# Fused cross-attention and layer norm in raw Bass: the final output tiles' normalisation on the Vector engine

A Trainium2 kernel in raw Bass, reviewed for correctness before it was run.

## The reference

~~~python
import numpy as np
import jax
import jax.numpy as jnp
def _softmax(x, axis=-1):
    return jax.nn.softmax(x, axis=axis)
def _gelu(x):
    return jax.nn.gelu(x, approximate=True)
def _silu(x):
    return jax.nn.silu(x)
def _sigmoid(x):
    return jax.nn.sigmoid(x)
def _layernorm(x, axis=-1, eps=1e-05):
    m = jnp.mean(x, axis=axis, keepdims=True)
    v = jnp.var(x, axis=axis, keepdims=True)
    return (x - m) / jnp.sqrt(v + eps)
def _scatter_add(tgt, idx, src, axis=0):
    return tgt.at[idx].add(src)
def _segment_sum(src, seg, n):
    return jax.ops.segment_sum(src, seg, n)
kernel_name = 'mk_xattn_seq_d1_seqx_r2_13e2b8'
def setup_inputs(seed: int=0):
    np.random.seed(seed)
    _w = jnp.asarray
    def _rec_inputs():
        import jax
        import jax.numpy as jnp
        _rk = jax.random.key(seed)
        x = -0.0002928 + 1 * jax.random.normal(jax.random.fold_in(_rk, 1), (8, 1024, 512), jnp.float32)
        _lenS = 1024 - jax.random.randint(jax.random.fold_in(_rk, 7), (8,), 0, max(1, 1024 // 4) + 1, jnp.int32)
        _lenS2 = 64 - jax.random.randint(jax.random.fold_in(_rk, 8), (8,), 0, max(1, 64 // 4) + 1, jnp.int32)
        _ctx_1024P = jax.random.normal(jax.random.fold_in(_rk, 11), (8, 16, 512), jnp.float32)
        _ctx_1024c = jax.random.dirichlet(jax.random.fold_in(_rk, 511), 0.3 * jnp.ones((16,), jnp.float32), (8, 64))
        _ctx_1024t = jnp.einsum('bsk,bkd->bsd', _ctx_1024c, _ctx_1024P)
        _ctx_1024t = _ctx_1024t * jax.lax.rsqrt(jnp.mean(jnp.square(_ctx_1024t)) + 1e-12) * 0.953939
        ctx_1024 = -1.39393e-06 + 0.999914 * (_ctx_1024t + 0.3 * jax.random.normal(jax.random.fold_in(_rk, 611), (8, 64, 512), jnp.float32))
        return (x, ctx_1024)
    x, ctx_1024 = _rec_inputs()
    def _L0_xattn_setup():
        import jax, jax.numpy as jnp
        import numpy as np
        D_MODEL = 512
        NUM_HEADS = 16
        D_K = D_MODEL // NUM_HEADS
        LN_EPS = 1e-05
        key = jax.random.key(seed)
        ks = jax.random.split(key, 9)
        B, S = (2, 1024)
        scale = 1.0 / np.sqrt(D_MODEL)
        return {'query': jax.random.normal(ks[0], (B, S, D_MODEL), jnp.float32), 'key': jax.random.normal(ks[1], (B, S, D_MODEL), jnp.float32), 'value': jax.random.normal(ks[2], (B, S, D_MODEL), jnp.float32), 'w_q': jax.random.normal(ks[3], (D_MODEL, D_MODEL), jnp.float32) * scale, 'w_k': jax.random.normal(ks[4], (D_MODEL, D_MODEL), jnp.float32) * scale, 'w_v': jax.random.normal(ks[5], (D_MODEL, D_MODEL), jnp.float32) * scale, 'w_o': jax.random.normal(ks[6], (D_MODEL, D_MODEL), jnp.float32) * scale, 'b_o': jnp.zeros((D_MODEL,), jnp.float32), 'ln_gamma': jnp.ones((D_MODEL,), jnp.float32), 'ln_beta': jnp.zeros((D_MODEL,), jnp.float32)}
    _L0_xattn_all = _L0_xattn_setup()
    _L0_xattn_in = {k: v for k, v in _L0_xattn_all.items() if k in ('w_q', 'w_k', 'w_v', 'w_o', 'b_o', 'ln_gamma', 'ln_beta')}
    del _L0_xattn_all
    return {'x': x, 'ctx_1024': ctx_1024, 'L0_xattn_w_q': _L0_xattn_in['w_q'], 'L0_xattn_w_k': _L0_xattn_in['w_k'], 'L0_xattn_w_v': _L0_xattn_in['w_v'], 'L0_xattn_w_o': _L0_xattn_in['w_o'], 'L0_xattn_b_o': _L0_xattn_in['b_o'], 'L0_xattn_ln_gamma': _L0_xattn_in['ln_gamma'], 'L0_xattn_ln_beta': _L0_xattn_in['ln_beta']}
def reference(x, ctx_1024, L0_xattn_w_q, L0_xattn_w_k, L0_xattn_w_v, L0_xattn_w_o, L0_xattn_b_o, L0_xattn_ln_gamma, L0_xattn_ln_beta):
    import jax
    import jax.numpy as jnp
    def _L0_xattn_ref(query, key, value, w_q, w_k, w_v, w_o, b_o, ln_gamma, ln_beta):
        import jax, jax.numpy as jnp
        import numpy as np
        D_MODEL = 512
        NUM_HEADS = 16
        D_K = D_MODEL // NUM_HEADS
        LN_EPS = 1e-05
        B, S, _ = query.shape
        Q = (query @ w_q.T).reshape(B, S, NUM_HEADS, D_K).transpose(0, 2, 1, 3)
        K = (key @ w_k.T).reshape(B, -1, NUM_HEADS, D_K).transpose(0, 2, 1, 3)
        V = (value @ w_v.T).reshape(B, -1, NUM_HEADS, D_K).transpose(0, 2, 1, 3)
        scores = jnp.einsum('bhqd,bhkd->bhqk', Q, K) / np.sqrt(D_K)
        attn = jax.nn.softmax(scores, axis=-1)
        ctx = jnp.einsum('bhqk,bhkd->bhqd', attn, V)
        ctx = ctx.transpose(0, 2, 1, 3).reshape(B, S, D_MODEL)
        out = ctx @ w_o.T + b_o
        x = out + query
        mu = jnp.mean(x, axis=-1, keepdims=True)
        var = jnp.mean(jnp.square(x - mu), axis=-1, keepdims=True)
        return (x - mu) * jax.lax.rsqrt(var + LN_EPS) * ln_gamma + ln_beta
    x = _L0_xattn_ref(x, ctx_1024, ctx_1024, L0_xattn_w_q, L0_xattn_w_k, L0_xattn_w_v, L0_xattn_w_o, L0_xattn_b_o, L0_xattn_ln_gamma, L0_xattn_ln_beta)
    return x
_drawn_inputs = setup_inputs
def setup_inputs(seed=0):
    import zlib
    import numpy as np
    out = dict(_drawn_inputs(seed))
    spreads = {'L0_xattn_b_o': (0.0, 0.1),
     'L0_xattn_ln_gamma': (1.0, 0.2),
     'L0_xattn_ln_beta': (0.0, 0.1)}
    factors = {}
    for name, (base, spread) in spreads.items():
        noise = np.random.default_rng([zlib.crc32(name.encode()), seed]).standard_normal(out[name].shape)
        drawn = base * np.exp(spread * noise) if base else spread * noise
        out[name] = jnp.asarray(drawn.astype(out[name].dtype))
    for name, factor in factors.items():
        out[name] = (out[name] * factor).astype(out[name].dtype)
    return out
~~~

## The kernel before

This version passed the check below.

~~~python
from collections import namedtuple
from contextlib import ExitStack
import concourse.bass as bass
from concourse import mybir
Step = namedtuple("Step", "c odd batch split stage1 stage2 output next_keys next_values")
def cross_attention_kernel(nc, xT, x, ctxT, wqT, wkT, wvT, woT, b_o, gamma, beta, out):
    fp32, fp32r = mybir.dt.float32, mybir.dt.float32r
    ALU, ACT, AX = mybir.AluOpType, mybir.ActivationFunctionType, mybir.AxisListType
    P = 128
    DM, ROWS = xT.shape
    CTX_ROWS = ctxT.shape[1]
    BATCHES, HEADS = 8, 16
    KEYS = CTX_ROWS // BATCHES
    DK = DM // HEADS
    KT = DM // P
    CHUNK = 512
    CHUNKS = ROWS // CHUNK
    G = KT
    HG = HEADS // G
    PAIRS = HG // 2
    UNITS = 2
    UH = UNITS * HG
    TILES = CHUNKS * G
    LAST = 2
    SCALE = float(DK) ** -0.5
    EPS = 1e-5
    assert CHUNKS == 2 * BATCHES and G == CHUNK // P and 2 * KEYS == P and KT * P == DM
    def step_of(c, odd, batch, whole=False):
        if whole:
            return Step(c, odd, batch, True, True, True, True, not odd, odd)
        return Step(c, odd, batch, 0 <= c + 2 < CHUNKS, 0 <= c + 1 < CHUNKS, 0 <= c < CHUNKS,
                    0 <= c - 1 < CHUNKS, not odd and 0 <= batch + 1 < BATCHES, odd and 0 <= batch < BATCHES)
    def all_slots(slot):
        def quarters(eng_step, before):
            for g in range(G):
                slot(eng_step, g, before if g == 0 else eng_step, (g - 1) % G)
        return quarters
    def all_steps(eng, slot):
        quarters = all_slots(slot)
        def fixed(c):
            return step_of(c, c % 2, (c + 1) // 2)
        for c in range(-2, 3):
            quarters(fixed(c), fixed(c - 1))
        with eng.Fori(1, BATCHES - 2) as i:
            even, odd = step_of(2 * i, 0, i, whole=True), step_of(2 * i + 1, 1, i + 1, whole=True)
            quarters(odd, even)
            quarters(step_of(2 * i + 2, 0, i + 1, whole=True), odd)
        for c in range(CHUNKS - 3, CHUNKS + 1):
            quarters(fixed(c), fixed(c - 1))
        slot(fixed(CHUNKS + 1), 0, fixed(CHUNKS), G - 1)
    def last_tile(st, g):
        return isinstance(st.c, int) and st.c == CHUNKS and g >= G - LAST
    def wait(eng, sem, value):
        if not isinstance(value, int) or value > 0:
            eng.wait_ge(sem, value)
    xT_v = xT.rearrange("(k p) n -> k p n", p=P)
    ctxT_v, wqT_v, wkT_v, wvT_v, woT_v = (
        a.rearrange("(k p) n -> k p n", p=P) for a in (ctxT, wqT, wkT, wvT, woT))
    with ExitStack() as ctx:
        def sb(name, shape, dt, stack=ctx):
            return stack.enter_context(nc.sbuf_tensor(name, shape, dt))
        def sem(name):
            return ctx.enter_context(nc.semaphore(name))
        wq_hi, wq_lo = sb("wq_hi", [P, KT, DM], fp32r), sb("wq_lo", [P, KT, DM], fp32r)
        wo_hi, wo_lo = sb("wo_hi", [P, KT, DM], fp32r), sb("wo_lo", [P, KT, DM], fp32r)
        keys_hi, keys_lo = sb("keys_hi", [P, G, CTX_ROWS], fp32r), sb("keys_lo", [P, G, CTX_ROWS], fp32r)
        values = sb("values", [P, BATCHES, HEADS // 2, DK], fp32)
        kbd_hi, kbd_lo = sb("kbd_hi", [P, G, HG * KEYS], fp32r), sb("kbd_lo", [P, G, HG * KEYS], fp32r)
        vbd_hi, vbd_lo = sb("vbd_hi", [P, G, PAIRS * P], fp32r), sb("vbd_lo", [P, G, PAIRS * P], fp32r)
        bias_row, gamma_row, beta_row = (sb(n, [P, DM], fp32) for n in ("bias_row", "gamma_row", "beta_row"))
        ident = sb("ident", [P, P], fp32)
        minus_half = sb("minus_half", [P, 1], fp32)
        xT_raw = sb("xT_raw", [P, KT, CHUNK], fp32)
        x_hi, x_lo = sb("x_hi", [P, 2, KT, CHUNK], fp32r), sb("x_lo", [P, 2, KT, CHUNK], fp32r)
        q_hi, q_lo = sb("q_hi", [P, 2, CHUNK], fp32r), sb("q_lo", [P, 2, CHUNK], fp32r)
        shifted = sb("shifted", [P, UNITS, CHUNK], fp32)
        row_max, row_sum, row_inv = (sb(n, [P, UNITS, UH], fp32) for n in ("row_max", "row_sum", "row_inv"))
        pT_hi, pT_lo = sb("pT_hi", [P, PAIRS, CHUNK], fp32r), sb("pT_lo", [P, PAIRS, CHUNK], fp32r)
        x_raw = sb("x_raw", [P, 2, DM], fp32)
        stats = sb("stats", [P, 2, 6], fp32)
        mean_var = sb("mean_var", [P, 2, 2], fp32)
        neg_mean, var_eps, rstd, shift = (sb(n, [P, 2], fp32) for n in ("neg_mean", "var_eps", "rstd", "shift"))
        with ExitStack() as first:
            wk_raw, wq_raw, ctx_raw, wv_raw, wo_raw = (
                sb(n, [P, KT, DM], fp32, first) for n in ("wk_raw", "wq_raw", "ctx_raw", "wv_raw", "wo_raw"))
        c_hi, c_lo = [None, None], [None, None]
        for odd in range(2):
            c_hi[odd] = sb(f"c_hi{odd}", [P, G, CHUNK], fp32r)
            c_lo[odd] = sb(f"c_lo{odd}", [P, G, CHUNK], fp32r)
        z = sb("z", [P, 2, DM], fp32)
        y = sb("y", [P, 2, DM], fp32)
        probs = sb("probs", [P, G, G, HG * KEYS], fp32)
        psum = {n: ctx.enter_context(nc.psum_tensor(n, [P, 512], fp32))
                for n in ("ps_q0", "ps_q1", "ps_s0", "ps_s1", "ps_t0", "ps_t1", "ps_c", "ps_o")}
        ps_q = [psum["ps_q0"], psum["ps_q1"]]
        ps_s = [psum["ps_s0"], psum["ps_s1"]]
        ps_t = [psum["ps_t0"], psum["ps_t1"]]
        ps_c, ps_o = psum["ps_c"], psum["ps_o"]
        ps_k = [ps_q[0], ps_q[1], ps_s[0], ps_s[1]]
        ps_v = [ps_t[0], ps_t[1], ps_o, ps_o]
        def output_bank(c, g):
            return ps_s[0] if isinstance(c, int) and c >= CHUNKS - 1 and g % 2 else ps_o
        ctx_loaded, wk_loaded, wv_loaded, wq_loaded, wo_loaded = (
            [sem(f"{n}_loaded{k}") for k in range(KT)] for n in ("ctx", "wk", "wv", "wq", "wo"))
        rows_loaded = sem("rows_loaded")
        xT_loaded = [sem(f"xT_loaded{k}") for k in range(KT)]
        x_loaded = [sem(f"x_loaded{s}") for s in range(2)]
        y_stored = [sem(f"y_stored{s}") for s in range(2)]
        blocks_zeroed, ident_zeroed, ident_done = sem("blocks_zeroed"), sem("ident_zeroed"), sem("ident_done")
        keys_product, keys_hi_done, keys_lo_done = sem("keys_product"), sem("keys_hi_done"), sem("keys_lo_done")
        values_product, values_done = sem("values_product"), sem("values_done")
        wq_hi_done, wq_lo_done, wo_hi_done, wo_lo_done = (
            sem(n) for n in ("wq_hi_done", "wq_lo_done", "wo_hi_done", "wo_lo_done"))
        x_hi_done, x_lo_done = sem("x_hi_done"), sem("x_lo_done")
        q_product, q_hi_done, q_lo_done = sem("q_product"), sem("q_hi_done"), sem("q_lo_done")
        kbd_done, vbd_hi_done, vbd_lo_done = sem("kbd_done"), sem("vbd_hi_done"), sem("vbd_lo_done")
        scores_done, max_done, shifted_done, exp_done = (
            sem(n) for n in ("scores_done", "max_done", "shifted_done", "exp_done"))
        sum_done, inv_done, probs_done = sem("sum_done"), sem("inv_done"), sem("probs_done")
        pT_done, pT_hi_done, pT_lo_done = sem("pT_done"), sem("pT_hi_done"), sem("pT_lo_done")
        c_product, c_hi_done, c_lo_done = sem("c_product"), sem("c_hi_done"), sem("c_lo_done")
        o_product, biased_done, z_done = sem("o_product"), sem("biased_done"), sem("z_done")
        stats_done, mean_var_done, moments_done = sem("stats_done"), sem("mean_var_done"), sem("moments_done")
        rstd_done, shift_done, normed_done, scaled_done, y_done = (
            sem(n) for n in ("rstd_done", "shift_done", "normed_done", "scaled_done", "y_done"))
        last_scaled_done, last_y_done = sem("last_scaled_done"), sem("last_y_done")
        def value_blocks(t, half, g):
            return t[64 * half:64 * half + 64, g, :].rearrange("p (x c) -> p x c", c=64)[
                :, 0:4:3, DK * half:DK * half + DK]
        block = ctx.enter_context(nc.Block())
        @block.sync
        def _(sp):
            for k in range(KT):
                sp.dma_start(ctx_raw[:, k, :], ctxT_v[k, :, :]).then_inc(ctx_loaded[k], 16)
            for k in range(KT):
                sp.dma_start(xT_raw[:, k, :], xT_v[k, :, 0:CHUNK]).then_inc(xT_loaded[k], 16)
            for k in range(KT):
                sp.dma_start(wv_raw[:, k, :], wvT_v[k, :, :]).then_inc(wv_loaded[k], 16)
            for row, src in ((bias_row, b_o), (gamma_row, gamma), (beta_row, beta)):
                sp.dma_start(row[:, :], src.partition_broadcast(P)).then_inc(rows_loaded, 16)
            for s in range(2):
                sp.dma_start(x_raw[:, s, :], x[s * P:(s + 1) * P, :]).then_inc(x_loaded[s], 16)
            for k in range(KT):
                sp.dma_start(wo_raw[:, k, :], woT_v[k, :, :]).then_inc(wo_loaded[k], 16)
            def slot(st, g, before, gb):
                c = st.c
                tile = 4 * (c - 1) + g
                if (st.output or before.output) and (not isinstance(c, int) or 1 < tile < TILES - LAST + 2):
                    wait(sp, y_done, tile - 1)
                    sp.dma_start(out[bass.ds(P * (tile - 2), P), :], y[:, g % 2, :]).then_inc(y_stored[g % 2], 16)
                if st.output and (not isinstance(c, int) or tile + 2 < TILES):
                    wait(sp, biased_done, tile + 1)
                    sp.dma_start(x_raw[:, g % 2, :], x[bass.ds(P * (tile + 2), P), :]
                                 ).then_inc(x_loaded[g % 2], 16)
                if st.split and (not isinstance(c, int) or c + 3 < CHUNKS):
                    wait(sp, x_lo_done, 4 * (c + 2) + g + 1)
                    sp.dma_start(xT_raw[:, g, :], xT_v[g, :, bass.ds(CHUNK * (c + 3), CHUNK)]
                                 ).then_inc(xT_loaded[g], 16)
            all_steps(sp, slot)
            for n in range(LAST):
                sp.wait_ge(last_y_done, n + 1)
                tile = TILES - LAST + n
                sp.dma_start(out[P * tile:P * (tile + 1), :], y[:, tile % 2, :]).then_inc(y_stored[tile % 2], 16)
            for s in range(2):
                sp.wait_ge(y_stored[s], 16 * TILES // 2)
        @block.tensor
        def _(pe):
            for g in range(G):
                for k in range(KT):
                    if g == 0:
                        pe.wait_ge(wk_loaded[k], 16)
                        pe.wait_ge(ctx_loaded[k], 16)
                    mm = nc.tensor.matmul(ps_k[g][:, :], wk_raw[:, k, g * P:(g + 1) * P], ctx_raw[:, k, :],
                                          start=(k == 0), stop=(k == KT - 1))
                mm.then_inc(keys_product, 1)
            def project_values(first, count):
                for b2, k in (divmod(n, KT) for n in range(first, first + count)):
                    if b2 == 3 and k == 0:
                        pe.wait_ge(values_done, 3)
                    pe.wait_ge(wv_loaded[k], 16)
                    mm = nc.tensor.matmul(ps_v[b2][:, :], ctx_raw[:, k, b2 * P:(b2 + 1) * P], wv_raw[:, k, :],
                                          start=(k == 0), stop=(k == KT - 1))
                    if k == KT - 1:
                        mm.then_inc(values_product, 1)
            def three_passes(dst, pairs):
                last = len(pairs) * 3 - 1
                n = 0
                for (l_hi, l_lo), (r_hi, r_lo) in pairs:
                    for lhs, rhs in ((l_lo, r_hi), (l_hi, r_lo), (l_hi, r_hi)):
                        mm = nc.tensor.matmul(dst, lhs, rhs, start=(n == 0), stop=(n == last))
                        n += 1
                return mm
            def slot(st, g, before, gb):
                c = st.c
                if st.stage1:
                    n = 4 * (c + 1) + g
                    par = 1 - st.odd
                    if g == 0:
                        wait(pe, x_lo_done, n + 4)
                        if isinstance(c, int) and c == -1:
                            pe.wait_ge(wq_lo_done, KT)
                    if isinstance(c, int) and c == -1:
                        pe.wait_ge(keys_lo_done, g + 1)
                    wait(pe, q_lo_done, n - 1)
                    three_passes(ps_q[g % 2][:, :], [
                        ((wq_hi[:, k, g * P:(g + 1) * P], wq_lo[:, k, g * P:(g + 1) * P]),
                         (x_hi[:, par, k, :], x_lo[:, par, k, :])) for k in range(KT)]).then_inc(q_product, 1)
                if isinstance(c, int) and c == -1:
                    project_values(2 * g, 2)
                if st.stage2:
                    n = 8 * c + 2 * g
                    wait(pe, probs_done, n + 2)
                    if isinstance(c, int) and c == 0 and g == 0:
                        pe.wait_ge(ident_done, 1)
                        pe.wait_ge(values_done, 2)
                    for pair in range(PAIRS):
                        wait(pe, pT_lo_done, n + pair - 1)
                        for t in range(G):
                            mm = nc.tensor.transpose(ps_t[pair][:, t * P:(t + 1) * P],
                                                     probs[:, g, t, pair * P:(pair + 1) * P], ident[:, :])
                        mm.then_inc(pT_done, 1)
                if isinstance(c, int) and c == 0:
                    project_values(8 + 2 * g, 1)
                if st.output:
                    n = 4 * (c - 1) + g
                    par = 1 - st.odd
                    if g == 0:
                        wait(pe, c_lo_done, n + 4)
                        if isinstance(c, int) and c == 1:
                            pe.wait_ge(wo_lo_done, KT)
                    if isinstance(c, int) and c == 1 and g == 0:
                        pe.wait_ge(values_done, 4)
                    if isinstance(c, int) and c >= CHUNKS - 1 and (c, g) != (CHUNKS - 1, 0):
                        pe.wait_ge(z_done, n - 1)
                        pe.wait_ge(shifted_done, 8 * CHUNKS)
                    else:
                        wait(pe, z_done, n)
                    three_passes(output_bank(c, g)[:, :], [
                        ((c_hi[par][:, k, g * P:(g + 1) * P], c_lo[par][:, k, g * P:(g + 1) * P]),
                         (wo_hi[:, k, :], wo_lo[:, k, :])) for k in range(KT)]).then_inc(o_product, 1)
                if st.stage1:
                    n = 4 * (c + 1) + g
                    wait(pe, q_lo_done, n + 1)
                    if st.odd:
                        wait(pe, kbd_done, 4 * st.batch + g + 1)
                    for u in range(UNITS):
                        wait(pe, shifted_done, 2 * n + u - 1)
                        for t in range(2):
                            rows = slice((2 * u + t) * P, (2 * u + t + 1) * P)
                            mm = three_passes(ps_s[u][:, t * 256:(t + 1) * 256], [
                                ((q_hi[:, g % 2, rows], q_lo[:, g % 2, rows]),
                                 (kbd_hi[:, g, :], kbd_lo[:, g, :]))])
                        mm.then_inc(scores_done, 1)
                if isinstance(c, int) and c == 0:
                    project_values(9 + 2 * g, 1)
                if st.stage2:
                    n = 4 * c + g
                    wait(pe, pT_lo_done, 2 * n + 2)
                    wait(pe, c_lo_done, n)
                    if not st.odd:
                        wait(pe, vbd_lo_done, 4 * st.batch + g + 1)
                    three_passes(ps_c[:, :], [
                        ((vbd_hi[:, g, pair * P:(pair + 1) * P], vbd_lo[:, g, pair * P:(pair + 1) * P]),
                         (pT_hi[:, pair, :], pT_lo[:, pair, :])) for pair in range(PAIRS)]).then_inc(c_product, 1)
            all_steps(pe, slot)
        @block.scalar
        def _(act):
            def to_hi(dst, src):
                return nc.scalar.activation(dst, src, ACT.Copy)
            for k in range(KT):
                act.dma_start(wk_raw[:, k, :], wkT_v[k, :, :]).then_inc(wk_loaded[k], 16)
            for k in range(KT):
                act.dma_start(wq_raw[:, k, :], wqT_v[k, :, :]).then_inc(wq_loaded[k], 16)
            for k in range(KT):
                act.wait_ge(wq_loaded[k], 16)
                to_hi(wq_hi[:, k, :], wq_raw[:, k, :]).then_inc(wq_hi_done, 1)
            def enter_values(batch, c, g):
                wait(act, c_product, 4 * c + g + 1)
                if isinstance(c, int) and c == -1:
                    act.wait_ge(values_done, 1)
                for half in range(2):
                    src = values[64 * half:64 * half + 64, bass.ds(batch, 1), PAIRS * g:PAIRS * (g + 1), :]
                    last = to_hi(value_blocks(vbd_hi, half, g), src.rearrange("p b r d -> p (b r) d"))
                last.then_inc(vbd_hi_done, 1)
            def exponentials(before, gb, u):
                n = 8 * (before.c + 1) + 2 * gb
                if u == 0:
                    wait(act, pT_done, n - 6)
                wait(act, shifted_done, n + u + 1)
                nc.scalar.activation(
                    probs[:, gb, 2 * u:2 * u + 2, :],
                    shifted[:, u, :].rearrange("p (t n) -> p t n", t=2),
                    ACT.Exp, scale=SCALE).then_inc(exp_done, 1)
            def slot(st, g, before, gb):
                c, cb = st.c, before.c
                if before.stage2:
                    if gb == 0:
                        wait(act, o_product, 4 * (cb - 1))
                    wait(act, c_product, 4 * cb + gb + 1)
                    to_hi(c_hi[before.odd][:, gb, :], ps_c[:, :]).then_inc(c_hi_done, 1)
                if st.split:
                    wait(act, xT_loaded[g], 16 * (c + 3))
                    if g == 0:
                        wait(act, q_product, 4 * c + 4)
                    to_hi(x_hi[:, st.odd, g, :], xT_raw[:, g, :]).then_inc(x_hi_done, 1)
                if isinstance(c, int) and c == -2:
                    act.wait_ge(keys_product, g + 1)
                    to_hi(keys_hi[:, g, :], ps_k[g][:, :]).then_inc(keys_hi_done, 1)
                if before.stage1:
                    exponentials(before, gb, 0)
                if st.stage1:
                    n = 4 * (c + 1) + g
                    wait(act, scores_done, 2 * (n - 1))
                    wait(act, q_product, n + 1)
                    to_hi(q_hi[:, g % 2, :], ps_q[g % 2][:, :]).then_inc(q_hi_done, 1)
                if before.stage1:
                    exponentials(before, gb, 1)
                if st.stage2:
                    wait(act, c_product, 4 * c + g)
                    for pair in range(PAIRS):
                        wait(act, pT_done, 8 * c + 2 * g + pair + 1)
                        to_hi(pT_hi[:, pair, :], ps_t[pair][:, :]).then_inc(pT_hi_done, 1)
                if before.output and not last_tile(before, gb):
                    n = 4 * (cb - 1) + gb
                    s = gb % 2
                    wait(act, shift_done, n + 1)
                    wait(act, y_stored[s], 16 * (2 * (cb - 1) + gb // 2))
                    nc.scalar.activation(y[:, s, :], z[:, s, :], ACT.Identity, bias=shift[:, s:s + 1],
                                         scale=rstd[:, s:s + 1]).then_inc(normed_done, 1)
                if before.next_keys:
                    wait(act, scores_done, 8 * (cb + 1) + 2 * gb + 2)
                    if isinstance(cb, int) and cb == -2:
                        act.wait_ge(keys_lo_done, gb + 1)
                        act.wait_ge(blocks_zeroed, 4)
                    for whole, bd in ((keys_hi, kbd_hi), (keys_lo, kbd_lo)):
                        for j in range(HG):
                            rows = slice(DK * j, DK * j + DK)
                            last = to_hi(bd[rows, gb, KEYS * j:KEYS * (j + 1)],
                                         whole[rows, gb, bass.ds(KEYS * (before.batch + 1), KEYS)].bitcast(fp32))
                    last.then_inc(kbd_done, 1)
                if isinstance(c, int) and c in (-1, 0) and g % 2:
                    b2 = 2 * (c + 1) + g // 2
                    act.wait_ge(values_product, b2 + 1)
                    for b in range(2):
                        for half in range(2):
                            src = ps_v[b2][KEYS * b:KEYS * (b + 1), :].rearrange(
                                "p (r h d) -> p r h d", h=2, d=DK)[:, :, half, :]
                            last = nc.scalar.activation(
                                values[64 * half:64 * half + 64, 2 * b2 + b, :, :], src, ACT.Copy)
                    last.then_inc(values_done, 1)
                if before.next_values:
                    enter_values(before.batch, cb, gb)
                if isinstance(c, int) and c == 0:
                    act.wait_ge(wo_loaded[g], 16)
                    to_hi(wo_hi[:, g, :], wo_raw[:, g, :]).then_inc(wo_hi_done, 1)
            all_steps(act, slot)
        @block.vector
        def _(dve):
            def to_lo(dst, whole, hi):
                return nc.vector.tensor_tensor(dst, whole, hi.bitcast(fp32), ALU.subtract)
            for t in (kbd_hi, kbd_lo, vbd_hi, vbd_lo):
                nc.vector.memset(t[:, :, :].bitcast(fp32), 0.0).then_inc(blocks_zeroed, 1)
            for k in range(KT):
                dve.wait_ge(wq_hi_done, k + 1)
                to_lo(wq_lo[:, k, :], wq_raw[:, k, :], wq_hi[:, k, :]).then_inc(wq_lo_done, 1)
            def enter_values(batch, g):
                dve.wait_ge(vbd_hi_done, 4 * batch + g + 1)
                for half in range(2):
                    src = values[64 * half:64 * half + 64, bass.ds(batch, 1), PAIRS * g:PAIRS * (g + 1), :]
                    last = to_lo(value_blocks(vbd_lo, half, g), src.rearrange("p b r d -> p (b r) d"),
                                 value_blocks(vbd_hi, half, g))
                last.then_inc(vbd_lo_done, 1)
            def maximum(before, gb, u):
                dve.wait_ge(scores_done, 8 * (before.c + 1) + 2 * gb + u + 1)
                nc.vector.tensor_reduce(row_max[:, u, :], ps_s[u][:, :].rearrange("p (h k) -> p h k", k=KEYS),
                                        axis=AX.X, op=ALU.max).then_inc(max_done, 1)
            def less_maximum(before, gb, u):
                n = 8 * (before.c + 1) + 2 * gb + u
                dve.wait_ge(max_done, n + 1)
                wait(dve, exp_done, n - 1)
                nc.vector.tensor_tensor(
                    shifted[:, u, :].rearrange("p (h k) -> p h k", k=KEYS),
                    ps_s[u][:, :].rearrange("p (h k) -> p h k", k=KEYS),
                    row_max[:, u, :].unsqueeze(2).to_broadcast([P, UH, KEYS]),
                    ALU.subtract).then_inc(shifted_done, 1)
            def exp_sum(before, gb, u):
                dve.wait_ge(exp_done, 8 * (before.c + 1) + 2 * gb + u + 1)
                nc.vector.tensor_reduce(
                    row_sum[:, u, :].rearrange("p (t h) -> p t h", t=2),
                    probs[:, gb, 2 * u:2 * u + 2, :].rearrange("p t (h k) -> p t h k", k=KEYS),
                    axis=AX.X, op=ALU.add).then_inc(sum_done, 1)
            def slot(st, g, before, gb):
                c, cb = st.c, before.c
                if isinstance(c, int) and c == -2:
                    dve.wait_ge(keys_hi_done, g + 1)
                    to_lo(keys_lo[:, g, :], ps_k[g][:, :], keys_hi[:, g, :]).then_inc(keys_lo_done, 1)
                if before.stage1:
                    maximum(before, gb, 0)
                if before.output:
                    dve.wait_ge(stats_done, 4 * (cb - 1) + gb + 1)
                if before.stage1:
                    maximum(before, gb, 1)
                if before.output:
                    nc.vector.bn_aggr(mean_var[:, gb % 2, :], stats[:, gb % 2, :]).then_inc(mean_var_done, 1)
                if before.stage1:
                    less_maximum(before, gb, 0)
                    less_maximum(before, gb, 1)
                if before.output:
                    s = gb % 2
                    dve.wait_ge(mean_var_done, 4 * (cb - 1) + gb + 1)
                    nc.vector.tensor_scalar(var_eps[:, s:s + 1], mean_var[:, s, 1:2], EPS, None, ALU.add)
                    nc.vector.tensor_scalar(neg_mean[:, s:s + 1], mean_var[:, s, 0:1], -1.0, None,
                                            ALU.mult).then_inc(moments_done, 1)
                if last_tile(before, gb):
                    s = gb % 2
                    n = gb - (G - LAST)
                    dve.wait_ge(y_stored[s], 16 * (TILES // 2 - 1))
                    nc.vector.scalar_tensor_tensor(out=y[:, s, :], in0=z[:, s, :], scalar=mean_var[:, s, 0:1],
                                                   in1=gamma_row[:, :], op0=ALU.subtract, op1=ALU.mult
                                                   ).then_inc(last_scaled_done, 1)
                    dve.wait_ge(last_scaled_done, n + 1)
                    dve.wait_ge(rstd_done, TILES - LAST + n + 1)
                    nc.vector.scalar_tensor_tensor(out=y[:, s, :], in0=y[:, s, :], scalar=rstd[:, s:s + 1],
                                                   in1=beta_row[:, :], op0=ALU.mult, op1=ALU.add
                                                   ).then_inc(last_y_done, 1)
                if before.stage2:
                    dve.wait_ge(c_hi_done, 4 * cb + gb + 1)
                    to_lo(c_lo[before.odd][:, gb, :], ps_c[:, :], c_hi[before.odd][:, gb, :]).then_inc(c_lo_done, 1)
                if before.stage1:
                    exp_sum(before, gb, 0)
                if st.stage1:
                    dve.wait_ge(q_hi_done, 4 * (c + 1) + g + 1)
                    to_lo(q_lo[:, g % 2, :], ps_q[g % 2][:, :], q_hi[:, g % 2, :]).then_inc(q_lo_done, 1)
                if before.stage1:
                    exp_sum(before, gb, 1)
                if st.stage2:
                    dve.wait_ge(pT_hi_done, 8 * c + 2 * g + 1)
                    to_lo(pT_lo[:, 0, :], ps_t[0][:, :], pT_hi[:, 0, :]).then_inc(pT_lo_done, 1)
                if before.stage1:
                    n = 8 * (cb + 1) + 2 * gb
                    dve.wait_ge(sum_done, n + 2)
                    wait(dve, probs_done, n)
                    nc.vector.reciprocal(row_inv[:, :, :], row_sum[:, :, :]).then_inc(inv_done, 1)
                if st.stage2:
                    dve.wait_ge(pT_hi_done, 8 * c + 2 * g + 2)
                    to_lo(pT_lo[:, 1, :], ps_t[1][:, :], pT_hi[:, 1, :]).then_inc(pT_lo_done, 1)
                if before.next_values:
                    enter_values(before.batch, gb)
                if st.output:
                    n = 4 * (c - 1) + g
                    s = g % 2
                    dve.wait_ge(o_product, n + 1)
                    dve.wait_ge(biased_done, n + 1)
                    nc.vector.tensor_tensor(z[:, s, :], output_bank(c, g)[:, :], z[:, s, :], ALU.add).then_inc(z_done, 1)
                    dve.wait_ge(z_done, n + 1)
                    nc.vector.bn_stats(stats[:, s, :], z[:, s, :]).then_inc(stats_done, 1)
                if isinstance(c, int) and c == 0:
                    dve.wait_ge(wo_hi_done, g + 1)
                    to_lo(wo_lo[:, g, :], wo_raw[:, g, :], wo_hi[:, g, :]).then_inc(wo_lo_done, 1)
            all_steps(dve, slot)
        @block.gpsimd
        def _(pool):
            nc.gpsimd.memset(minus_half[:, :], -0.5)
            nc.gpsimd.memset(ident[:, :], 0.0).then_inc(ident_zeroed, 1)
            pool.wait_ge(ident_zeroed, 1)
            nc.gpsimd.affine_select(out=ident[:, :], in_=ident[:, :], compare_op=ALU.not_equal, fill=1.0,
                                    base=0, pattern=[[-1, P]], channel_multiplier=1).then_inc(ident_done, 1)
            pool.wait_ge(ident_done, 1)
            def slot(st, g, before, gb):
                c, cb = st.c, before.c
                if st.split:
                    n = 4 * (c + 2) + g
                    pool.wait_ge(x_hi_done, n + 1)
                    nc.gpsimd.tensor_tensor(x_lo[:, st.odd, g, :], xT_raw[:, g, :],
                                            x_hi[:, st.odd, g, :].bitcast(fp32), ALU.subtract
                                            ).then_inc(x_lo_done, 1)
                if before.output:
                    n = 4 * (cb - 1) + gb
                    s = gb % 2
                    pool.wait_ge(moments_done, n + 1)
                    nc.gpsimd.tensor_tensor(rstd[:, s:s + 1], var_eps[:, s:s + 1], minus_half[:, :], ALU.pow
                                            ).then_inc(rstd_done, 1)
                    pool.wait_ge(rstd_done, n + 1)
                    nc.gpsimd.tensor_tensor(shift[:, s:s + 1], neg_mean[:, s:s + 1], rstd[:, s:s + 1], ALU.mult
                                            ).then_inc(shift_done, 1)
                if st.output:
                    n = 4 * (c - 1) + g
                    s = g % 2
                    if isinstance(c, int) and c == 1 and g == 0:
                        pool.wait_ge(rows_loaded, 48)
                    wait(pool, x_loaded[s], 16 * (2 * (c - 1) + g // 2 + 1))
                    wait(pool, normed_done, n - 1)
                    nc.gpsimd.tensor_tensor(z[:, s, :], x_raw[:, s, :], bias_row[:, :], ALU.add
                                            ).then_inc(biased_done, 1)
                if before.stage1:
                    pool.wait_ge(inv_done, 4 * (cb + 1) + gb + 1)
                    for u in range(UNITS):
                        part = probs[:, gb, 2 * u:2 * u + 2, :].rearrange("p t (h k) -> p t h k", k=KEYS)
                        inv = row_inv[:, u, :].rearrange("p (t h) -> p t h", t=2)
                        nc.gpsimd.tensor_tensor(part, part, inv.unsqueeze(3).to_broadcast([P, 2, HG, KEYS]),
                                                ALU.mult).then_inc(probs_done, 1)
                if before.output and not last_tile(before, gb):
                    n = 4 * (cb - 1) + gb
                    s = gb % 2
                    pool.wait_ge(normed_done, n + 1)
                    nc.gpsimd.tensor_tensor(y[:, s, :], y[:, s, :], gamma_row[:, :], ALU.mult
                                            ).then_inc(scaled_done, 1)
                    pool.wait_ge(scaled_done, n + 1)
                    nc.gpsimd.tensor_tensor(y[:, s, :], y[:, s, :], beta_row[:, :], ALU.add
                                            ).then_inc(y_done, 1)
            all_steps(pool, slot)
def kernel(x, ctx_1024, L0_xattn_w_q, L0_xattn_w_k, L0_xattn_w_v, L0_xattn_w_o, L0_xattn_b_o,
           L0_xattn_ln_gamma, L0_xattn_ln_beta):
    import numpy as np
    import concourse.bacc as bacc
    from concourse.bass_utils import run_bass_kernel_spmd
    x = np.asarray(x)
    rows = x.reshape(-1, x.shape[-1])
    ctx_rows = np.asarray(ctx_1024).reshape(-1, x.shape[-1])
    arrays = {"xT": rows.T, "x": rows, "ctxT": ctx_rows.T,
              "wqT": np.asarray(L0_xattn_w_q).T, "wkT": np.asarray(L0_xattn_w_k).T,
              "wvT": np.asarray(L0_xattn_w_v).T, "woT": np.asarray(L0_xattn_w_o).T,
              "b_o": np.asarray(L0_xattn_b_o), "gamma": np.asarray(L0_xattn_ln_gamma),
              "beta": np.asarray(L0_xattn_ln_beta)}
    arrays = {f"in_{name}": np.ascontiguousarray(a) for name, a in arrays.items()}
    nc = bacc.Bacc("TRN2", target_bir_lowering=False, num_devices=1)
    args = [nc.dram_tensor(name, a.shape, mybir.dt.from_np(a.dtype), kind="ExternalInput").ap()
            for name, a in arrays.items()]
    out = nc.dram_tensor("out", rows.shape, mybir.dt.from_np(rows.dtype), kind="ExternalOutput").ap()
    cross_attention_kernel(nc, *args, out)
    result = run_bass_kernel_spmd(nc, [arrays], core_ids=[0])
    return result.results[0]["out"].reshape(x.shape)
~~~

## The change

The kernel pipelines 64 output tiles through projection, attention, output projection and layer norm. For most tiles, the Scalar and GpSimd engines apply the normalisation. This version extends the short tail path from the last two tiles to the last four, so that the Vector engine finishes the whole final chunk with two fused `scalar_tensor_tensor` operations per tile. Because the tail now uses each `y` slot twice, the wait on `y_stored` is computed per tile, so that a slot is rewritten only after its previous store has landed.

~~~diff
--- before.py
+++ after.py
@@ -20,9 +20,9 @@
     PAIRS = HG // 2
     UNITS = 2
     UH = UNITS * HG
     TILES = CHUNKS * G
-    LAST = 2
+    LAST = 4
     SCALE = float(DK) ** -0.5
     EPS = 1e-5
     assert CHUNKS == 2 * BATCHES and G == CHUNK // P and 2 * KEYS == P and KT * P == DM
     def step_of(c, odd, batch, whole=False):
@@ -413,9 +413,9 @@
                                             ALU.mult).then_inc(moments_done, 1)
                 if last_tile(before, gb):
                     s = gb % 2
                     n = gb - (G - LAST)
-                    dve.wait_ge(y_stored[s], 16 * (TILES // 2 - 1))
+                    dve.wait_ge(y_stored[s], 16 * ((TILES - LAST + n) // 2))
                     nc.vector.scalar_tensor_tensor(out=y[:, s, :], in0=z[:, s, :], scalar=mean_var[:, s, 0:1],
                                                    in1=gamma_row[:, :], op0=ALU.subtract, op1=ALU.mult
                                                    ).then_inc(last_scaled_done, 1)
                     dve.wait_ge(last_scaled_done, n + 1)
~~~

## The check

The check is the build for the chip, then a run in the instruction-level simulator with its race detector on. The run must end, and the outputs must be finite and agree with the reference within bounds. The ways it can end:

A. it passes
B. a data race: two accesses to the same memory (SBUF, PSUM or DRAM) that nothing orders, a PSUM bank conflict among them
C. a semaphore race: a wait that different increments can meet, or an increment or clear that is not ordered with a wait and can change what the wait sees
D. deadlock or hang: instructions wait on each other for ever, whether the build finds the cycle, the simulator stops, or the run times out
E. NaN or inf turns up in an output or on the way
F. wrong values: finite, but they differ from the reference by more than the check allows
G. a read of memory that was never written or still holds another tile's data, or an access out of bounds
H. the build refuses the kernel: no space, an operand or instruction that the hardware rules do not allow, or a check of the builder such as low-precision accumulation
I. the chip stops the program with an error

## The review, before the run

With `CHUNKS = 16` and `G = 4`, `TILES` is 64. `LAST = 4` makes `last_tile` true for every quarter of c = 16, which is tiles 60 to 63. Tiles 0 to 59 keep the Scalar/GpSimd path.

**Stores from `y`: safe.** The `sync` slot stores tile − 2 while `1 < tile < TILES - LAST + 2`, so tile runs from 2 to 61 and tiles 0 to 59 are stored. The largest wait there is `y_done` 60, and GpSimd makes exactly 60 such increments. The closing loop stores tiles 60 to 63 behind `last_y_done` 1 to 4. The end wait is 16 · 32 per slot, which equals 32 stores per slot.

**Reuse of `y` on the Vector engine: safe.** The new wait is `16 * ((TILES - LAST + n) // 2)`.
- Tiles 60 and 61 wait for 30 stores of their slot, the last being tile 58 or 59.
- Tiles 62 and 63 wait for 31, which includes tile 60 or 61. That store follows `last_y_done`, raised two quarters earlier, so there is no cycle here.
- At each wait no further store on that semaphore can be in flight, so partial DMA counts cannot satisfy it.

**`rstd` for tail tiles: safe.** GpSimd computes `rstd` and `shift` for every tile, the tail included. The Vector wait `rstd_done, TILES - LAST + n + 1` asks for 61 to 64.

**`gamma_row`, `beta_row`: safe.** GpSimd waits for `rows_loaded` 48 before its first `biased_done`, so the Vector reads are ordered behind it.

**Reuse of `z`: the place that deserves the least trust.** GpSimd writes `x + bias` into `z[:, s, :]` for tile n. It must first know that tile n − 2 has been read. It uses `wait(pool, normed_done, n - 1)`, with n = `4 * (c - 1) + g`, on every output tile.

The only increment of `normed_done` is the Scalar activation under `if before.output and not last_tile(before, gb)`. It therefore counts normalised tiles outside the tail.
- Before the change that was tiles 0 to 61, or 62 increments. The largest wait, at n = 63, is 62, so it fits exactly.
- After the change it is tiles 0 to 59, or 60 increments. At c = 16:
  - n = 60 waits for 59, which is met.
  - n = 61 waits for 60, which is met.
  - n = 62 waits for 61, which never comes.
  - n = 63 would wait for 62.

Neither `last_scaled_done` nor any other semaphore stands in for the missing counts. The change did not touch this wait.

**Following the stop.** In slot (16, 2) GpSimd first makes `rstd` and `shift` for tile 61, then stops at `normed_done` 61.
- The Vector engine finishes tile 61 through the tail path, then stops at `dve.wait_ge(biased_done, n + 1)` with value 63.
- TensorE issues tile 62, because `z_done` 61 is met, and stops on tile 63 at `z_done` 62.
- Sync stores tiles 60 and 61, then waits for `last_y_done` 3.
- No remaining instruction can raise `normed_done`, so the run cannot end.

**Earlier failures: none found.**
- Writes of `z` for tiles 60 and 61 are covered by `normed_done` 59 and 60.
- `shift` for tile 60 is rewritten after GpSimd has already seen `normed_done` 59, so the Scalar read of tile 58 is over.
- `mean_var` and `rstd` of tile 60 would be rewritten only by tile 62, whose statistics never exist.
- The PSUM banks, including `output_bank`'s `ps_s[0]`, and their waits are unchanged and passed before.
- SBUF allocation, shapes and instruction kinds are unchanged, so a build refusal is unlikely.
- The tail arithmetic is `(z - mean) * gamma * rstd + beta`, the right formula.

Chances: A 2%, B 2%, C 1%, D 93%, E 0%, F 1%, G 0%, H 1%, I 0%.

Forecast: D

## The result

The version deadlocked.

~~~text
DeadlockException: Deadlock detected!
simulate(): machine quiescent with 14 timeline(s) still parked — deadlock:
  core 0 I-447: parked on SemWait { wait: SyncWait { sync_type: semaphore, id: 174, ant_name: Some("last_y_done"), wait_mode: sem_ge_imm, wait_value: Some(3), wait_reg: None }, receive_overhead_ns: 0 }
  core 0 I-5248: parked on SemWait { wait: SyncWait { sync_type: semaphore, id: 163, ant_name: Some("biased_done"), wait_mode: sem_ge_imm, wait_value: Some(63), wait_reg: None }, receive_overhead_ns: 7 }
  core 0 I-5250: parked on DeviceAcquire { device: Engine { engine: DVE, component: WAIT_STAGE }, role: OTHER, parts: DeviceParts { mask: 65535, mode: 0 } }
  core 0 I-5252: parked on DeviceAcquire { device: Engine { engine: DVE, component: WAIT_STAGE }, role: OTHER, parts: DeviceParts { mask: 65535, mode: 0 } }
  core 0 I-5254: parked on DeviceAcquire { device: Engine { engine: DVE, component: WAIT_STAGE }, role: OTHER, parts: DeviceParts { mask: 65535, mode: 0 } }
  core 0 I-5255: parked on DeviceAcquire { device: Engine { engine: DVE, component: WAIT_STAGE }, role: OTHER, parts: DeviceParts { mask: 65535, mode: 0 } }
  core 0 I-5257: parked on DeviceAcquire { device: Engine { engine: DVE, component: WAIT_STAGE }, role: OTHER, parts: DeviceParts { mask: 65535, mode: 0 } }
  core 0 I-5259: parked on DeviceAcquire { device: Engine { engine: DVE, component: WAIT_STAGE }, role: OTHER, parts: DeviceParts { mask: 65535, mode: 0 } }
  core 0 I-5865: parked on SemWait { wait: SyncWait { sync_type: semaphore, id: 170, ant_name: Some("normed_done"), wait_mode: sem_ge_imm, wait_value: Some(61), wait_reg: None }, receive_overhead_ns: 35 }
  core 0 I-5867: parked on DeviceAcquire { device: Engine { engine: Pool, component: WAIT_STAGE }, role: OTHER, parts: DeviceParts { mask: 65535, mode: 0 } }
  core 0 I-5869: parked on DeviceAcquire { device: Engine { engine: Pool, component: WAIT_STAGE }, role: OTHER, parts: DeviceParts { mask: 65535, mode: 0 } }
  core 0 I-5871: parked on DeviceAcquire { device: Engine { engine: Pool, component: WAIT_STAGE }, role: OTHER, parts: DeviceParts { mask: 65535, mode: 0 } }
  core 0 I-5883: parked on SemWait { wait: SyncWait { sync_type: semaphore, id: 97, ant_name: Some("barrier_Pool_Activation_PE_DVE_SP_release"), wait_mode: sem_ge_imm, wait_value: Some(1), wait_reg: None }, receive_overhead_ns: 4 }
  core 0 I-5885: parked on SemWait { wait: SyncWait { sync_type: semaphore, id: 97, ant_name: Some("barrier_Pool_Activation_PE_DVE_SP_release"), wait_mode: sem_ge_imm, wait_value: Some(1), wait_reg: None }, receive_overhead_ns: 12 }
[cut]
~~~

## The repair

A later version passed the same check. Against the failing version:

~~~diff
--- before.py
+++ after.py
@@ -489,7 +489,10 @@
                     if isinstance(c, int) and c == 1 and g == 0:
                         pool.wait_ge(rows_loaded, 48)
                     wait(pool, x_loaded[s], 16 * (2 * (c - 1) + g // 2 + 1))
-                    wait(pool, normed_done, n - 1)
+                    if isinstance(c, int) and n - 2 >= TILES - LAST:
+                        pool.wait_ge(last_y_done, n - 1 - (TILES - LAST))
+                    else:
+                        wait(pool, normed_done, n - 1)
                     nc.gpsimd.tensor_tensor(z[:, s, :], x_raw[:, s, :], bias_row[:, :], ALU.add
                                             ).then_inc(biased_done, 1)
                 if before.stage1:
~~~

## Why

**The fault.** GpSimd protects `z[:, s, :]` from being overwritten too early with `wait(pool, normed_done, n - 1)`, on every output tile. The only increment of `normed_done` is the Scalar activation under `if before.output and not last_tile(before, gb)`. `LAST` decides which tiles `last_tile` takes off that path, and so how many increments exist.

- With `LAST = 2`, Scalar normalises tiles 0 to 61, which is 62 increments. The largest wait, at n = 63, is 62.
- With `LAST = 4`, it normalises tiles 0 to 59, which is 60 increments. In the last chunk, c = 16, n runs from 60 to 63 and the waits are 59, 60, 61 and 62. The third cannot be met.

This is not two engines each holding what the other needs. The increment that GpSimd waits for does not exist in the program.

**How the message comes about.** In slot (16, 2), n = 62. GpSimd first makes `rstd` and `shift` for tile 61, then reaches the `normed_done` wait. The `tensor_tensor` after that wait would raise `biased_done` to 63. The message shows `normed_done` parked at 61.

In its own slot (16, 2), Vector first finishes tile 61 on the tail path, raising `last_y_done` to 2. Later in that slot it waits for `biased_done` 63, which GpSimd's parked instruction stream holds back. The message shows that wait.

Tile 62's tail stands in Vector's slot (16, 3), after that wait, and only it would raise `last_y_done` to 3. Sync has issued the stores of tiles 60 and 61 and waits for 3, the first line of the message. The `WAIT_STAGE` lines for DVE and Pool are instructions held up on those two engines.

Fourteen parked timelines are announced and fourteen are printed. None waits on `z_done`. Two wait on the closing barrier. Since SP, DVE and Pool are stuck, those two fit Activation and PE, whose programs can run to the end.

**The repair.** Only the GpSimd wait changes. For n = 62 and 63 the slot's previous tile, n − 2, is a tail tile. GpSimd then waits for `last_y_done` 1 or 2, through `n - 1 - (TILES - LAST)`. All other tiles keep the old wait, whose largest value becomes 60.

This cures the fault. On the tail path Vector, not Scalar, reads `z` to normalise it. `last_y_done` comes from the second operation, which is issued behind `dve.wait_ge(last_scaled_done, n + 1)`, so the first operation's read of `z` is complete.

It adds no cycle. Vector raises `last_y_done` 1 in slot (16, 1) and 2 in slot (16, 2), the latter ahead of its `biased_done` 63 wait. The `rstd_done` counts 61 and 62 that those need are made by GpSimd before its new waits.

**What has nothing to do with it.** The changed `y_stored` wait is sound and the repair leaves it. The old value, 16 · 31, would have made tile 60 wait for a store of tile 60 itself (not run). The tail arithmetic is also untouched.

**Not settled.** By reading, the `moments_done` wait earlier in the same GpSimd slot may already order the `z` write behind Vector's reads, because Vector's `last_scaled_done` wait comes before that increment. Merely skipping the wait for n = 62 and 63 might therefore also pass; not run.

## On a chip

It would hang on a chip too: by the code, no instruction can bring `normed_done` to 61, whatever the timing. The Trainium skill's page "Debugging Trainium Hangs" lists unsatisfiable semaphore waits among the causes of kernel-level hangs; no chip run is shown.

## The review in hindsight

The forecast and the cause were right. The deciding step was to count the increments of `normed_done` under its guard, 60 after the change, against every value of `n - 1` in the last chunk. That gave 61 at n = 62 as the first impossible wait. The run also confirmed Vector at `biased_done` 63 and Sync at `last_y_done` 3.

One step was wrong: "TensorE issues tile 62, because `z_done` 61 is met, and stops on tile 63 at `z_done` 62." Vector's addition for tile 61 is done, so `z_done` stands at 62, since tiles 0 to 61 make 62 increments. Tile 63's wait `pe.wait_ge(z_done, n - 1)` asks for exactly 62 and is met. TensorE therefore runs to its end, and no `z_done` wait is among the parked lines. Counting `z_done` with the same care as `normed_done` would have shown it. The slip did not affect the forecast.

## What to carry to other kernels

When a change moves trips from one path to another, list every semaphore that the old path increments and recount it against the largest wait of each engine that uses it. Here the old bound fitted exactly, 62 against 62, so moving two more tiles off the path left a wait short. For a wait that guards the reuse of a buffer, check that it follows every read of the data being replaced, whichever engine now makes that read; the repaired wait follows Vector's reads of `z`.
